# A change to a kernel

A Trainium2 kernel in raw Bass. Each change is traced through the code before it is run; then its result is given, and at the end why.

## The inputs

From the reference program:

~~~python
kernel_name = 'mk_gnn_preln_d1_gnn_r64_40eea1'
~~~

The reference program's inputs, by name, type and shape:

~~~text
x: float32 [100000, 128]
src: int32 [25000]
dst: int32 [25000]
edge_attr_64: float32 [25000, 64]
L0_gnn_msg_w1: float32 [192, 128]
L0_gnn_msg_b1: float32 [128]
L0_gnn_msg_w2: float32 [128, 128]
L0_gnn_msg_b2: float32 [128]
L0_gnn_upd_w1: float32 [256, 128]
L0_gnn_upd_b1: float32 [128]
L0_gnn_upd_w2: float32 [128, 128]
L0_gnn_upd_b2: float32 [128]
~~~

## The kernel

This version passes the check below. Parts that the changes do not touch are left out, as marked.

~~~python
import concourse.bass as bass
from concourse import mybir
from concourse.alu_op_type import AluOpType as ALU
from contextlib import ExitStack
def bass_preln_gnn(
    nc: bass.Bass,
    x: bass.AP,
    src: bass.AP,
    dst: bass.AP,
    edge_attr: bass.AP,
    msg_w1: bass.AP,
    msg_b1: bass.AP,
# ... lines 13 to 19 left out
):
    f32 = mybir.dt.float32
    bf16 = mybir.dt.bfloat16
    i32 = mybir.dt.int32
    ACT = mybir.ActivationFunctionType
    AX = mybir.AxisListType
    NODES, D = x.shape
    EDGES, DE = edge_attr.shape
    EPS = 1e-5
    P = 128
    T = 16
    GN = P * T
    C = 4
    GE = P * C
    Q = T // 4
    G = -(-NODES // GN)
    LAST = G - 1
    R = 4
    QV = 2
    TV = 9
    AHEAD = 2
    assert 2 * DE == P and C == 4 and T == 16 and 8 < TV < 12
    assert G == -(-EDGES // GE) and LAST % R == 0
    NODE_LAST = NODES - GN
    EDGE_LAST = EDGES - GE
    CARRY_LAST = EDGE_LAST - 1 - (LAST - 1) * GE
# ... lines 46 to 51 stand in the diff
    SW = EDGES // SB
    FLAT = 4 * SW + (4 + SB) * GE + 2
    assert SW * SB == EDGES
    ctx = ExitStack()
    with ctx:
        def sb(name, shape, dt=f32):
            return ctx.enter_context(nc.sbuf_tensor(name, shape, dt))
        def ps(name):
            return ctx.enter_context(nc.psum_tensor(name, [P, 512], f32))
        def sem(name):
            return ctx.enter_context(nc.semaphore(name))
        mask_dram = nc.dram_tensor("mask_dram", [G, GE], bf16, kind="Internal").ap()
        src_sorted = nc.dram_tensor("src_sorted", [EDGES, 1], i32, kind="Internal").ap()
        dst_sorted = nc.dram_tensor("dst_sorted", [EDGES, 1], i32, kind="Internal").ap()
        erow_dram = nc.dram_tensor("erow_dram", [G * GE, D], f32, kind="Internal").ap()
        attr_sorted = nc.dram_tensor("attr_sorted", [EDGES, DE], f32, kind="Internal").ap()
        W1a = sb("W1a", [D, D])
# ... lines 69 to 82 stand in the diff
        xin = [sb(f"xin{s}", [P, T, D]) for s in range(R)]
        y = [sb(f"y{s}", [P, T, D]) for s in range(2)]
        hT = [sb(f"hT{s}", [D, 512]) for s in range(2)]
        uT = [sb(f"uT{q}", [D, 4, P]) for q in range(Q)]
        xs = [sb(f"xs{s}", [P, C, D]) for s in range(R)]
        xd = [sb(f"xd{s}", [P, C, D]) for s in range(R)]
        ys = [sb(f"ys{s}", [P, C, D]) for s in range(2)]
        yd = [sb(f"yd{s}", [P, C, D]) for s in range(2)]
        ea = [sb(f"ea{s}", [P, C, DE]) for s in range(2)]
        mask = [sb(f"mask{s}", [P, GE], bf16) for s in range(2)]
        run = [sb(f"run{s}", [D, GE]) for s in range(2)]
        hsT, hdT, eaT = sb("hsT", [D, GE]), sb("hdT", [D, GE]), sb("eaT", [P, 2 * P])
        zT, ueT = sb("zT", [D, GE]), sb("ueT", [D, C, P])
# ... lines 96 to 103 left out
        DEXT = FLAT - GE - 2
        dext = flat[0:G, DEXT:DEXT + GE + 2].bitcast(i32)
        d_prev, d_cur, d_next = dext[:, 0:GE], dext[:, 1:GE + 1], dext[:, 2:GE + 2]
        srow = ueT[0:G, :, :].rearrange("g c p -> g (c p)").bitcast(i32)
        gidx = sb("gidx", [G, 1], i32)
# ... lines 109 to 120 stand in the diff
        skip = sb("skip", [P, 1])
        flags = sb("flags", [1, 2], i32)
        bT = [ps("bT0"), ps("bT1")]
# ... lines 124 to 129 stand in the diff
        s_store = [sem(f"s_store{s}") for s in range(R)]
        s_keep = [sem(f"s_keep{s}") for s in range(R)]
        s_scat = [sem(f"s_scat{s}") for s in range(R)]
        s_late, s_back = sem("s_late"), sem("s_back")
        s_w, s_dext, s_srow, s_mstore = sem("s_w"), sem("s_dext"), sem("s_srow"), sem("s_mstore")
        s_fill, s_ident, s_iota = sem("s_fill"), sem("s_ident"), sem("s_iota")
        s_idc, s_bad = sem("s_idc"), sem("s_bad")
        s_sorted_keys = sem("s_sorted_keys")
        s_flag_ps, s_flag = sem("s_flag_ps"), sem("s_flag")
        s_mrow, s_idf, s_idx_ps, s_idx = sem("s_mrow"), sem("s_idf"), sem("s_idx_ps"), sem("s_idx")
        s_w2t_ps, s_w2t, s_v_ps, s_v = sem("s_w2t_ps"), sem("s_w2t"), sem("s_v_ps"), sem("s_v")
        s_ln = sem("s_ln")
        s_root = sem("s_root")
        s_tiles_stats = sem("s_tiles_stats")
        s_y = sem("s_y")
        s_ye = sem("s_ye")
        s_y2, s_y3 = sem("s_y2"), sem("s_y3")
        v_c2 = sem("v_c2")
        s_c2 = sem("s_c2")
        p_hT, p_ea, p_hs, p_hd = sem("p_hT"), sem("p_ea"), sem("p_hs"), sem("p_hd")
        p_pre, p_z, p_m, p_out, p_oute = (sem(n) for n in ("p_pre", "p_z", "p_m", "p_out", "p_oute"))
# ... lines 151 to 156 stand in the diff
        dst_blk = flat[0:G, 0:SW].bitcast(i32)
        pos_blk = flat[0:G, SW:2 * SW]
        cmp_a, cmp_b = flat[0:G, 2 * SW:3 * SW], flat[0:G, 3 * SW:4 * SW]
        base_f = 4 * SW
        own = flat[0:G, base_f:base_f + GE]
        own_b = flat[0:G, base_f + GE:base_f + 2 * GE]
# ... lines 163 to 168 stand in the diff
        def filled(i, k, slots):
            return (R // slots) * i + k // slots + 1
        def node_rows(t, base):
            return t[bass.ds(base, GN), :].rearrange("(p t) d -> p t d", t=T)
        def attr_rows(t, base):
# ... lines 174 to 183 stand in the diff
        def _(sp):
# ... lines 185 to 201 stand in the diff
                for b in range(SB):
                    if b:
                        sp.wait_ge(r_step, 4 * GE * b)
                    sp.dma_start(dst_blk, dst[b * SW:(b + 1) * SW].partition_broadcast(G)).then_inc(r_blk, 16)
                sp.wait_ge(r_rank, 1)
                def attr_column(c):
                    rest = edge_attr[0:LAST * GE, :].rearrange("(g n) d -> g n d", n=GE)[:, c, :]
                    sp.dma_start(attr_row[0:LAST, :], rest).then_inc(r_row, 16)
                    sp.dma_start(attr_row[LAST:G, :], edge_attr[bass.ds(c + EDGE_LAST, 1), :]).then_inc(r_row, 16)
                attr_column(0)
                with sp.Fori(1, GE) as c:
                    sp.wait_ge(r_scat, c * 48)
                    attr_column(c)
# ... lines 215 to 227 stand in the diff
            def load_edges(g, base, s):
                m = mask_dram[bass.ds(g, 1), :].rearrange("a n -> (a n)")
                sp.dma_start(mask[s][:, :], m.partition_broadcast(P)).then_inc(s_ea[s], 16)
                with sp.If(unsorted != 0):
                    sp.dma_start(ea[s][:, :, :], attr_rows(attr_sorted, base)).then_inc(s_ea[s], 16)
                with sp.If(unsorted == 0):
# ... lines 234 to 236 left out
            def keep_rows(g, s):
                sp.wait_ge(v_oute, g + 1)
                sp.dma_start(erow_dram[bass.ds(g * GE, GE), :].rearrange("(p c) d -> p c d", c=C),
                             xd[s][:, :, :]).then_inc(s_keep[s], 16)
# ... lines 241 to 272 left out
            for k in range(R):
                sp.wait_ge(s_keep[k], 16 * (LAST // R))
                sp.wait_ge(s_store[k], 16 * (LAST // R + Q * (k == 0)))
        @block.gpsimd
        def _(pool):
            def carry_wait(n=0):
                pool.tensor_tensor(out=pad[:, n:n + 1], in0=ident[0:1, 0:1], in1=ident[0:1, 0:1], op=ALU.add)
# ... lines 280 to 291 stand in the diff
                pool.iota(pos_blk, pattern=[[1, SW]], base=0, channel_multiplier=0,
                          allow_small_or_imprecise_dtypes=True).then_inc(r_iota, 1)
                pool.iota(own, pattern=[[1, GE]], base=0, channel_multiplier=0,
                          allow_small_or_imprecise_dtypes=True).then_inc(r_iota, 1)
                pool.wait_ge(r_rank, 1)
                pool.wait_ge(s_srow, 32)
                with pool.Fori(0, GE) as c:
                    pool.wait_ge(r_row, (c + 1) * 32)
                    pool.tensor_copy(rank_col, rank[:, bass.ds(c, 1)]).then_inc(r_col, 1)
                    pool.tensor_copy(src_col, srow[:, bass.ds(c, 1)]).then_inc(r_col, 1)
                    pool.tensor_copy(dst_col, dext[:, bass.ds(c + 1, 1)]).then_inc(r_col, 1)
                    pool.wait_ge(r_col, 3 * (c + 1))
                    carry_wait()
                    off = bass.IndirectOffsetOnAxis(rank_col, 0)
                    pool.indirect_dma_start(attr_sorted, off, attr_row, None).then_inc(r_scat, 16)
                    pool.indirect_dma_start(src_sorted, off, src_col, None).then_inc(r_scat, 16)
# ... lines 308 to 313 stand in the diff
                                            bass.IndirectOffsetOnAxis(in_idx[:, g, n, c:c + 1], 0)).then_inc(s_src[g % R], 16)
            def scatter(g, table):
# ... lines 316 to 326 stand in the diff
                    if old >= 0:
                        pool.wait_ge(s_ye, 2 * old + 1)
                    gather(0, xs[n % R], n)
                    if old >= 0:
# ... lines 331 to 336 stand in the diff
                    scatter(g - 1, row_idx)
            pool.wait_ge(v_oute, G)
            pool.wait_ge(s_store[LAST % R], 16 * (LAST // R + Q))
# ... lines 340 to 352 stand in the diff
                    pool.wait_ge(s_back, 16 * (g + 1))
                    pool.wait_ge(s_oi, g + 1)
                    carry_wait()
                    for c in range(C):
                        pool.indirect_dma_start(out, bass.IndirectOffsetOnAxis(o_idx[:, c:c + 1], 0), xd[0][:, c, :], None,
# ... lines 358 to 371 stand in the diff
                        last.then_inc(s_y3, 1)
            def norm_edges(s, r, js):
                for j in js:
                    t, tile, k = (xs[r], ys, j) if j < C else (xd[r], yd, j - C)
                    last = nc.scalar.activation(tile[s][:, k, :], t[:, k, :], ACT.Identity,
# ... lines 377 to 389 stand in the diff
                nc.scalar.activation(st_root[:, j], st_v[:, j], ACT.Sqrt).then_inc(s_root, 1)
            root(0, slice(0, T))
            act.wait_ge(s_w2t_ps, 1)
# ... lines 393 to 405 stand in the diff
            def evac_u(g, k):
                act.wait_ge(p_pre, Q * g + k + 1)
                nc.scalar.activation(uT[k][:, :, :].rearrange("d c p -> d (c p)"), bP[0][:, :], ACT.Relu,
                                     bias=c1[:, 0:1]).then_inc(a_u, 1)
            def group(i, k):
                g, s = R * i + k, k % 2
                more = not isinstance(g, int) or g < LAST
                act.wait_ge(p_hT, Q * g + 2)
                relu_scaled(hT[1][:, :], bT[1][:, :]).then_inc(a_hT, 1)
                act.wait_ge(p_ea, g + 1)
                nc.scalar.activation(eaT[:, :], bM[:, 0:2 * P], ACT.Copy).then_inc(a_ea, 1)
# ... lines 417 to 437 left out
                nc.scalar.activation(ueT[:, :, :].rearrange("d c p -> d (c p)"), run[s][:, :], ACT.Relu,
                                     bias=c1[:, 0:1]).then_inc(a_ue, 1)
                if more:
                    act.wait_ge(s_ln, LN * (g + 3))
                    norm_edges(1 - s, (k + 1) % R, range(0, C))
                evac_u(g, 3)
                if more:
                    norm_edges(1 - s, (k + 1) % R, range(C, NE))
                    act.wait_ge(p_hT, Q * g + 5)
                    relu_scaled(hT[0][:, :], bT[0][:, :]).then_inc(a_hT, 1)
                    norm_tiles(1 - s, (k + 1) % R, range(TV, T - 4))
            for g in range(G):
# ... lines 450 to 538 stand in the diff
                V_.tensor_tensor(out=st_dif[:, j], in0=st[:, j, 1], in1=st[:, j, 4], op=ALU.subtract).then_inc(s_ln, 1)
                V_.scalar_tensor_tensor(out=st_q[:, j], in0=st[:, j, 2], scalar=float(D) * EPS, in1=st[:, j, 5],
                                        op0=ALU.add, op1=ALU.add).then_inc(s_ln, 1)
                V_.tensor_tensor(out=st_sum[:, j], in0=st[:, j, 1], in1=st[:, j, 4], op=ALU.add).then_inc(s_ln, 1)
                dve.wait_ge(s_ln, n + 1)
                V_.tensor_tensor(out=st_dd[:, j], in0=st_dif[:, j], in1=st_dif[:, j], op=ALU.mult).then_inc(s_ln, 1)
                dve.wait_ge(s_ln, n + 3)
                V_.tensor_scalar(mean[s][:, j], st_sum[:, j], 0.5, None, ALU.mult).then_inc(s_ln, 1)
                dve.wait_ge(s_ln, n + 4)
                V_.scalar_tensor_tensor(out=st_v[:, j], in0=st_dd[:, j], scalar=float(D) / 4, in1=st_q[:, j],
                                        op0=ALU.mult, op1=ALU.add).then_inc(s_ln, 1)
# ... lines 550 to 579 left out
            def norm(g, r, q, start=None):
                s = r % 2
                start = 4 * q if start is None else start
                for k in range(start, min(4 * q + 4, TV)):
                    last = norm_tile(s, r, k)
                last.then_inc(s_y, 1)
            dense_tiles = slice(0, T)
            dve.wait_ge(s_x[0], 16)
            stats(0, range(T)).then_inc(s_tiles_stats, 1)
            ln_variance(0, 0, dense_tiles)
            ln_inverse(0, dense_tiles)
            ln_newton1(0, dense_tiles)
# ... lines 592 to 600 stand in the diff
            ln_variance(1, 0, edge_tiles)
            ln_inverse(1, edge_tiles)
# ... lines 603 to 636 stand in the diff
                    dve.wait_ge(v_c2, g + 1)
                if q >= 2:
                    dve.wait_ge((s_y2, s_y3)[q - 2], g + 1)
                o = xin[r][:, 4 * q:4 * q + 4, :].rearrange("p t d -> p (t d)")
                V_.tensor_tensor(out=o, in0=bO[q % 2][:, :], in1=o, op=ALU.add).then_inc(v_out, 1)
            def group(i, k):
                g, s = R * i + k, k % 2
                more = not isinstance(g, int) or g < LAST
                if more:
                    nxt = (k + 1) % R
                    dve.wait_ge(s_x[nxt], 16 * filled(i, k + 1, R))
                    dve.wait_ge(s_ln, LN * (g + 2))
# ... lines 649 to 669 left out
                if more:
                    ln_rstd(g + 2, 1 - s)
                    wait(dve, p_hT, Q * g)
                    dve.wait_ge(s_ln, LN * (g + 3) - 2)
                    norm_tile(1 - s, (k + 1) % R, 0)
                    ln_starts(g + 2, 1 - s, g + 1)
                    norm_tile(1 - s, (k + 1) % R, 1)
# ... lines 677 to 682 stand in the diff
                    with_c2(g + 1, (k + 1) % R)
                add_out(g, k % R, 2)
                if not more:
                    add_out(g, k % R, 3)
                dve.wait_ge(p_oute, g + 1)
                o = xd[k % R][:, :, :]
# ... lines 689 to 716 stand in the diff
                return last
            def quarter(s, q):
                return [y[s][:, k, :] for k in range(4 * q, 4 * q + 4)]
            def update(g, k, h):
                pe.wait_ge(a_hT, Q * g + k + 1)
# ... lines 722 to 739 stand in the diff
                pe.wait_ge(s_y, (Q - 1) * g + 2)
                wait(pe, a_hT, Q * g)
                pe.wait_ge(s_ea[s], 32 * filled(i, k, 2))
                wait(pe, v_run, g)
                transposed(bT[1], quarter(s, 1)).then_inc(p_hT, 1)
                transposed(bM, [ea[s][:, c:c + 2, :].rearrange("p c d -> p (c d)") for c in range(0, C, 2)]).then_inc(p_ea, 1)
                wait(pe, a_u, Q * g)
                update(g, 0, hT[0])
                pe.wait_ge(s_ye, 2 * g + 1)
                pe.wait_ge(a_hT, Q * g + 1)
                transposed(bT[0], [ys[s][:, c, :] for c in range(C)]).then_inc(p_hs, 1)
                pe.wait_ge(s_y, (Q - 1) * g + 3)
                pe.wait_ge(s_y2, g + 1)
                pe.wait_ge(a_hT, Q * g + 2)
                transposed(bT[1], quarter(s, 2)).then_inc(p_hT, 1)
                pe.wait_ge(a_ea, g + 1)
                wait(pe, a_z, g)
                for h in range(2):
                    mm(bP[1][:, :].rearrange("d (j h p) -> d j h p", j=2, h=2)[:, :, h, :], W1b[h][:, :],
                       eaT[:, :].rearrange("d (j p) -> d j p", j=2), start=h == 0, stop=False)
                pe.wait_ge(a_hs, g + 1)
                mm(bP[1][:, :], W1a[:, :], hsT[:, :], start=False, stop=True).then_inc(p_z, 1)
                pe.wait_ge(a_u, Q * g + 1)
                update(g, 1, hT[1])
                pe.wait_ge(s_ye, 2 * g + 2)
                transposed(bT[0], [yd[s][:, c, :] for c in range(C)]).then_inc(p_hd, 1)
# ... lines 766 to 772 stand in the diff
                pe.wait_ge(a_hd, g + 1)
# ... lines 774 to 779 stand in the diff
                pe.wait_ge(v_out, Q * g + 1)
                bias(bO[0], g)
                pe.wait_ge(a_u, Q * g + 3)
                update(g, 3, hT[1])
                output(bO[0], uT[2], True).then_inc(p_out, 1)
                if more:
                    pe.wait_ge(s_y, (Q - 1) * g + 4)
# ... lines 787 to 792 stand in the diff
                if more:
                    update_edges()
                pe.wait_ge(v_out, Q * g + 2)
                bias(bO[1], g)
                pe.wait_ge(a_u, Q * g + 4)
                output(bO[1], uT[3], True).then_inc(p_out, 1)
# ... lines 799 to 820 left out
~~~

## The check

Each version is built for the chip and then run in the instruction-level simulator with its race detector on. The run must end, and the outputs must be finite and agree with the reference within bounds. A version can fail by a data race, a semaphore race, a deadlock, NaN or inf, wrong values, a read of memory that it has not written, or a refusal by the build. The simulator fills memory that was never written with NaN and refuses most reads of bytes that still belong to an earlier tile.

## Change 1, to the kernel above

~~~diff
--- before.py
+++ after.py
@@ -46,6 +46,8 @@
     FAR = 1 << 20
     SQD = float(D) ** 0.5
     NT = T + 2 * C
+    NB = 65
+    FIRST = 2 * AHEAD * C
     LN = 12
     NE = 6
     SB = 10
@@ -69,14 +71,14 @@
         W1b = [sb(f"W1b{h}", [P, D]) for h in range(2)]
         W2, W2T, U1b, V = sb("W2", [D, D]), sb("W2T", [D, D]), sb("U1b", [D, D]), sb("V", [D, D])
         U1a, U2 = sb("U1a", [D, D]), sb("U2", [D, D])
-        b1, b2, c1 = sb("b1", [D, 1]), sb("b2", [D, 3]), sb("c1", [D, 1])
-        c2 = sb("c2", [3, 2 * D])
-        c2_hi, c2_mid, c2_lo = (sb(n, [3, 2 * D], bf16) for n in ("c2_hi", "c2_mid", "c2_lo"))
-        c2_rest, c2_rest2, c2_sum, c2_sum2 = (sb(n, [3, 2 * D]) for n in ("c2_rest", "c2_rest2", "c2_sum", "c2_sum2"))
+        b1, b2, c1 = sb("b1", [D, 1]), sb("b2", [D, NB]), sb("c1", [D, 1])
+        c2 = sb("c2", [P, 2 * D])
+        c2_hi, c2_mid, c2_lo = (sb(n, [NB, 2 * D], bf16) for n in ("c2_hi", "c2_mid", "c2_lo"))
+        c2_rest, c2_rest2 = (sb(n, [NB, 2 * D]) for n in ("c2_rest", "c2_rest2"))
         c2_parts = sb("c2_parts", [P, 4, D], bf16)
         vb_parts = sb("vb_parts", [P, D], bf16)
         ones_b = sb("ones_b", [P, GE], bf16)
-        c2_rows = sb("c2_rows", [P, D])
+        c2_rows = c2[:, 0:D]
         ident = sb("ident", [P, P])
         ones = sb("ones", [P, P])
         pad = sb("pad", [1, 2])
@@ -109,12 +111,14 @@
         bound = sb("bound", [G, 1])
         lastg = sb("lastg", [G, 1])
         far_flag = sb("far_flag", [G, 1])
-        sf, df, wf = hsT[0:G, :], hdT[0:G, :], zT[0:G, :]
-        same_next, bad, first = (uT[n][0:G, :, :].rearrange("g c p -> g (c p)") for n in range(1, Q))
+        dkey = hdT[0:G, :]
+        raw = run[0][0:FIRST, 0:P].bitcast(i32)
+        rawf = run[0][0:FIRST, P:2 * P]
         bad_sum = sb("bad_sum", [G, 2])
         mrow = sb("mrow", [G, GE], bf16)
         in_idx, out_idx = sb("in_idx", [P, G, 2, C], i32), sb("out_idx", [P, G, C], i32)
         starts = sb("starts", [P, G, C])
+        first_idx = sb("first_idx", [P, 2, AHEAD, C], i32)
         row_idx = sb("row_idx", [P, G, C], i32)
         o_idx = sb("o_idx", [P, C], i32)
         rank_col, src_col, dst_col = (o_idx[0:G, n:n + 1] for n in range(3))
@@ -124,6 +128,7 @@
         bP = [ps("bP0"), ps("bP1")]
         bO = [ps("bO0"), ps("bO1")]
         bM, bE = ps("bM"), ps("bE")
+        late_ps = bE[:, C * G:C * G + 1]
         s_x = [sem(f"s_x{s}") for s in range(R)]
         s_ea = [sem(f"s_ea{s}") for s in range(2)]
         s_src = [sem(f"s_src{s}") for s in range(R)]
@@ -151,6 +156,8 @@
         a_hT, a_ea, a_hs, a_hd, a_u, a_z, a_ue = (sem(n) for n in ("a_hT", "a_ea", "a_hs", "a_hd", "a_u", "a_z", "a_ue"))
         v_run, v_out, v_oute = sem("v_run"), sem("v_out"), sem("v_oute")
         v_init = sem("v_init")
+        s_raw, s_rawf, s_first_ps, s_first = sem("s_raw"), sem("s_rawf"), sem("s_first_ps"), sem("s_first")
+        s_again, s_gathered, s_zero = sem("s_again"), sem("s_gathered"), sem("s_zero")
         r_blk, r_step, r_rank, r_row, r_scat, r_dma = (sem(n) for n in ("r_blk", "r_step", "r_rank", "r_row", "r_scat", "r_dma"))
         r_iota, r_col = sem("r_iota"), sem("r_col")
         s_skip, s_oi = sem("s_skip"), sem("s_oi")
@@ -163,6 +170,7 @@
         part = flat[0:G, base_f + 2 * GE:base_f + 2 * GE + SB * GE].rearrange("p (b c) -> p b c", b=SB)
         rank = flat[0:G, base_f + (2 + SB) * GE:base_f + (3 + SB) * GE].bitcast(i32)
         attr_row = cmp_a[:, 0:DE]
+        sf, df, wf, same_next, bad, first = (part[:, n, :] for n in range(6))
         def wait(eng, s, count):
             if not (isinstance(count, int) and count <= 0):
                 eng.wait_ge(s, count)
@@ -174,10 +182,10 @@
             return t[bass.ds(base, GE), :].rearrange("(c p) d -> p c d", c=C)
         def col(v):
             return v.rearrange("(n a) -> n a", a=1)
-        W_LOADS = 14 * 16
+        W_LOADS = 13 * 16
         def plus_c2(eng, t):
             n = t.shape[1]
-            return eng.tensor_tensor(out=t, in0=t, in1=c2_rows[:, :].rearrange("p (a d) -> p a d", a=1).to_broadcast([P, n, D]),
+            return eng.tensor_tensor(out=t, in0=t, in1=c2_rows.rearrange("p (a d) -> p a d", a=1).to_broadcast([P, n, D]),
                                      op=ALU.add)
         block = ctx.enter_context(nc.Block())
         @block.sync
@@ -185,17 +193,21 @@
             def load_x(base, s):
                 sp.dma_start(xin[s][:, :, :], node_rows(x, base)).then_inc(s_x[s], 16)
             def load_keys(d):
-                mid = bass.AP(tensor=d.tensor, offset=d.offset + GE - 1, ap=[[GE, LAST - 1], [1, GE + 2]])
-                sp.dma_start(dext[1:LAST, :], mid).then_inc(s_dext, 16)
+                for a, b in ((1, 33), (33, LAST)):
+                    mid = bass.AP(tensor=d.tensor, offset=d.offset + a * GE - 1, ap=[[GE, b - a], [1, GE + 2]])
+                    sp.dma_start(dext[a:b, :], mid).then_inc(s_dext, 16)
                 sp.dma_start(dext[0:1, 1:GE + 2], d[0:GE + 1].rearrange("(a n) -> a n", a=1)).then_inc(s_dext, 16)
                 sp.dma_start(dext[LAST:G, 0:GE + 1], d[EDGE_LAST - 1:EDGES].rearrange("(a n) -> a n", a=1)).then_inc(s_dext, 16)
             def load_src(v):
                 sp.dma_start(srow[0:LAST, :], v[0:LAST * GE].rearrange("(g n) -> g n", n=GE)).then_inc(s_srow, 16)
                 sp.dma_start(srow[LAST:G, :], v[EDGE_LAST:EDGES].rearrange("(g n) -> g n", n=GE)).then_inc(s_srow, 16)
+            for n, d in enumerate((src, dst)):
+                sp.dma_start(raw[n * AHEAD * C:(n + 1) * AHEAD * C, :],
+                             d[0:AHEAD * GE].rearrange("(m p) -> m p", p=P)).then_inc(s_raw, 16)
             sp.wait_ge(s_fill, 2)
             load_keys(dst)
+            load_x(0, 0)
             load_src(src)
-            load_x(0, 0)
             sp.wait_ge(s_flag, 1)
             unsorted = sp.value_load(flags[0:1, 0:1])
             with sp.If(unsorted != 0):
@@ -215,13 +227,16 @@
                 sp.wait_ge(r_scat, GE * 48)
                 load_keys(dst_sorted.rearrange("n a -> (n a)"))
                 load_src(src_sorted.rearrange("n a -> (n a)"))
-                sp.wait_ge(s_dext, 96)
+                sp.wait_ge(s_dext, 128)
                 sp.wait_ge(s_srow, 64)
-            sp.wait_ge(s_dext, 48)
+            sp.wait_ge(s_dext, 64)
             sp.wait_ge(s_srow, 32)
             sp.sem_inc(s_sorted_keys, 1)
             load_x(GN, 1)
             load_x(2 * GN, 2)
+            with sp.If(unsorted != 0):
+                sp.wait_ge(s_again, AHEAD * 2 * C * 16)
+            sp.sem_inc(s_gathered, 1)
             sp.wait_ge(s_mrow, 1)
             sp.dma_start(mask_dram, mrow[:, :]).then_inc(s_mstore, 16)
             sp.wait_ge(s_mstore, 16)
@@ -280,12 +295,40 @@
             pool.memset(dext[:, 0:1], -1).then_inc(s_fill, 1)
             pool.memset(dext[:, GE + 1:GE + 2], FAR).then_inc(s_fill, 1)
             pool.iota(gidx[:, :], pattern=[[0, 1]], base=0, channel_multiplier=1).then_inc(s_iota, 1)
+            pool.memset(b2[:, :], 0.0).then_inc(s_zero, 1)
             pool.memset(ident[:, :], 0.0).then_inc(s_ident, 1)
             pool.memset(ones[:, :], 1.0).then_inc(s_ident, 1)
             pool.wait_ge(s_ident, 2)
             pool.affine_select(out=ident[:, :], in_=ident[:, :], compare_op=ALU.not_equal, fill=1.0,
                                base=0, pattern=[[-1, P]], channel_multiplier=1).then_inc(s_ident, 1)
             pool.wait_ge(s_ident, 3)
+            def first_gather(g):
+                for n, t in enumerate((xs[g], xd[g])):
+                    for c in range(C):
+                        pool.indirect_dma_start(t[:, c, :], None, x,
+                                                bass.IndirectOffsetOnAxis(first_idx[:, n, g, c:c + 1], 0)).then_inc(s_src[g], 16)
+            def split_biases():
+                pool.wait_ge(s_w, W_LOADS)
+                pool.wait_ge(s_v, 2)
+                pool.wait_ge(v_init, 6)
+                pool.tensor_copy(c2_hi[:, :], c2[0:NB, :]).then_inc(s_c2, 1)
+                pool.wait_ge(s_c2, 1)
+                pool.tensor_tensor(out=c2_rest[:, :], in0=c2[0:NB, :], in1=c2_hi[:, :], op=ALU.subtract).then_inc(s_c2, 1)
+                pool.wait_ge(s_c2, 2)
+                pool.tensor_copy(c2_mid[:, :], c2_rest[:, :]).then_inc(s_c2, 1)
+                pool.wait_ge(s_c2, 3)
+                pool.tensor_tensor(out=c2_rest2[:, :], in0=c2_rest[:, :], in1=c2_mid[:, :], op=ALU.subtract).then_inc(s_c2, 1)
+                pool.wait_ge(s_c2, 4)
+                pool.tensor_copy(c2_lo[:, :], c2_rest2[:, :]).then_inc(s_c2, 1)
+                pool.wait_ge(s_c2, 5)
+                for row, t in ((0, c2_hi), (32, c2_mid), (64, c2_lo)):
+                    pool.tensor_copy(vb_parts[row:row + 1, :], t[row:row + 1, D:2 * D]).then_inc(s_c2, 1)
+                    pool.tensor_copy(c2_parts[row:row + 1, :, :], t[row:row + 1, 0:D].rearrange("p (a d) -> p a d", a=1)
+                                     .to_broadcast([1, 4, D])).then_inc(s_c2, 1)
+            pool.wait_ge(s_first, 1)
+            first_gather(0)
+            split_biases()
+            first_gather(1)
             pool.wait_ge(s_flag, 1)
             unsorted = pool.value_load(flags[0:1, 0:1])
             with pool.If(unsorted != 0):
@@ -308,6 +351,13 @@
                     pool.indirect_dma_start(dst_sorted, off, dst_col, None).then_inc(r_scat, 16)
                     pool.wait_ge(r_scat, (c + 1) * 48)
                     carry_wait(1)
+                pool.wait_ge(s_idx, 3)
+                for g in range(AHEAD):
+                    pool.wait_ge(s_src[g], 2 * C * 16)
+                    for n, t in enumerate((xs[g], xd[g])):
+                        for c in range(C):
+                            pool.indirect_dma_start(t[:, c, :], None, x,
+                                                    bass.IndirectOffsetOnAxis(in_idx[:, g, n, c:c + 1], 0)).then_inc(s_again, 16)
             def gather(n, t, g):
                 for c in range(C):
                     pool.indirect_dma_start(t[:, c, :], None, x,
@@ -316,11 +366,7 @@
                 for c in range(C):
                     pool.indirect_dma_start(out, bass.IndirectOffsetOnAxis(table[:, g, c:c + 1], 0), xd[g % R][:, c, :], None,
                                             bounds_check=NODES - 1, oob_is_err=False).then_inc(s_scat[g % R], 16)
-            pool.wait_ge(s_idx, 2)
-            for g in range(AHEAD):
-                gather(0, xs[g % R], g)
-                gather(1, xd[g % R], g)
-            pool.wait_ge(s_idx, 5)
+            pool.wait_ge(s_idx, 3)
             for g in range(G):
                 n, old = g + AHEAD, g + AHEAD - R
                 if n < G:
@@ -331,6 +377,10 @@
                         pool.wait_ge(s_scat[n % R], 16 * C * (old // R + 1))
                         pool.wait_ge(s_keep[n % R], 16 * (old // R + 1))
                     gather(1, xd[n % R], n)
+                if g == 1:
+                    pool.wait_ge(s_idx, 5)
+                    pool.wait_ge(s_flag, 2)
+                    late = pool.value_load(flags[0:1, 1:2])
                 if g > 0:
                     pool.wait_ge(v_oute, g)
                     pool.wait_ge(s_store[(g - 1) % R], 16 * ((g - 1) // R + 1))
@@ -340,13 +390,10 @@
             for k in range(R):
                 pool.wait_ge(s_scat[k], 16 * C * (LAST // R))
             scatter(LAST, out_idx)
-            for k in range(R):
-                pool.wait_ge(s_scat[k], 16 * C * (LAST // R + (k == 0)))
-            pool.wait_ge(s_flag, 2)
-            late = pool.value_load(flags[0:1, 1:2])
             with pool.If(late != 0):
                 for k in range(R):
                     pool.wait_ge(s_keep[k], 16 * (LAST // R))
+                    pool.wait_ge(s_scat[k], 16 * C * (LAST // R + (k == 0)))
                 with pool.Fori(0, LAST) as g:
                     pool.tensor_copy(o_idx[:, :], out_idx[:, g, :]).then_inc(s_oi, 1)
                     pool.dma_start(xd[0][:, :, :], erow_dram[bass.ds(g * GE, GE), :].rearrange("(p c) d -> p c d", c=C)).then_inc(s_back, 16)
@@ -358,14 +405,18 @@
                                                 bounds_check=NODES - 1, oob_is_err=False).then_inc(s_late, 16)
                     pool.wait_ge(s_late, 16 * C * (g + 1))
                     carry_wait(1)
+            for k in range(R):
+                pool.wait_ge(s_scat[k], 16 * C * (LAST // R + (k == 0)))
         @block.scalar
         def _(act):
             def relu_scaled(o, i):
                 return nc.scalar.activation(o, i, ACT.Relu, scale=SQD)
-            def norm_tiles(s, r, js):
+            def norm_tiles(s, r, js, first=False):
                 for j in js:
                     last = nc.scalar.activation(y[s][:, j, :], xin[r][:, j, :], ACT.Identity,
                                                 scale=rstd[s][:, j:j + 1], bias=shift[s][:, j:j + 1])
+                    if first and j in (3, 7, TV - 1):
+                        last.then_inc(s_y, 1)
                     if j == 3 * T // 4 - 1:
                         last.then_inc(s_y2, 1)
                     if j == T - 1:
@@ -377,13 +428,12 @@
                                                 scale=rstd[s][:, T + j:T + j + 1], bias=shift[s][:, T + j:T + j + 1])
                     if k == C - 1:
                         last.then_inc(s_ye, 1)
-            act.wait_ge(s_dext, 48)
-            act.wait_ge(v_init, 4)
-            for t, v in ((W2[:, :], msg_w2), (U1b[:, :], upd_w1[D:2 * D, :]), (b2[:, 0:1], col(msg_b2)), (b2[:, 1:2], col(msg_b2)),
-                         (b2[:, 2:3], col(msg_b2)), (b1[:, :], col(msg_b1)), (c1[:, :], col(upd_b1)),
+            act.wait_ge(s_zero, 1)
+            act.wait_ge(v_init, 2)
+            for t, v in ((W2[:, :], msg_w2), (U1b[:, :], upd_w1[D:2 * D, :]), (b2[:, 0:1], col(msg_b2)), (b2[:, 32:33], col(msg_b2)),
+                         (b2[:, 64:65], col(msg_b2)), (U1a[:, :], upd_w1[0:D, :]), (c1[:, :], col(upd_b1)),
                          (W1a[:, :], msg_w1[0:D, :]), (W1b[0][0:DE, :], msg_w1[D:D + DE, :]), (W1b[1][DE:P, :], msg_w1[D:D + DE, :]),
-                         (U1a[:, :], upd_w1[0:D, :]), (U2[:, :], upd_w2),
-                         (c2[:, 0:D], upd_b2.partition_broadcast(3)), (c2_rows[:, :], upd_b2.partition_broadcast(P))):
+                         (b1[:, :], col(msg_b1)), (U2[:, :], upd_w2), (c2[:, 0:D], upd_b2.partition_broadcast(P))):
                 act.dma_start(t, v).then_inc(s_w, 16)
             def root(chain, j=slice(0, NT)):
                 act.wait_ge(s_ln, LN * chain + 6)
@@ -393,13 +443,14 @@
             nc.scalar.activation(W2T[:, :], bM[:, 0:D], ACT.Copy).then_inc(s_w2t, 1)
             act.wait_ge(s_v_ps, 1)
             nc.scalar.activation(V[:, :], bE[:, 0:D], ACT.Copy).then_inc(s_v, 1)
-            nc.scalar.activation(c2[:, D:2 * D], bE[0:3, D:2 * D], ACT.Copy).then_inc(s_v, 1)
+            nc.scalar.activation(c2[0:NB, D:2 * D], bE[0:NB, D:2 * D], ACT.Copy).then_inc(s_v, 1)
             act.wait_ge(s_v, 2)
             act.wait_ge(s_w, W_LOADS)
+            act.wait_ge(s_ln, LN)
+            norm_tiles(0, 0, range(0, T // 2), True)
             act.wait_ge(p_hT, 1)
             relu_scaled(hT[0][:, :], bT[0][:, :]).then_inc(a_hT, 1)
-            act.wait_ge(s_ln, LN)
-            norm_tiles(0, 0, range(TV, T - 4))
+            norm_tiles(0, 0, range(T // 2, T - 4), True)
             root(1, slice(T, NT))
             act.wait_ge(s_ln, 2 * LN)
             norm_edges(0, 0, range(NE))
@@ -450,89 +501,29 @@
                 group(g // R, g % R)
         @block.vector
         def _(dve):
-            nc.vector.memset(run[1][:, :], 0.0).then_inc(v_init, 1)
-            nc.vector.memset(ones_b[:, :], 1.0).then_inc(v_init, 1)
             for h in range(2):
                 nc.vector.memset(W1b[h][:, :], 0.0).then_inc(v_init, 1)
+            nc.vector.memset(ones_b[:, :], 1.0).then_inc(v_init, 1)
+            nc.vector.memset(vb_parts[:, :], 0.0).then_inc(v_init, 1)
+            dve.wait_ge(s_raw, 32)
+            nc.vector.tensor_copy(rawf, raw).then_inc(s_rawf, 1)
             nc.vector.memset(c2_parts[:, :, :], 0.0).then_inc(v_init, 1)
-            nc.vector.memset(vb_parts[:, :], 0.0).then_inc(v_init, 1)
+            dve.wait_ge(s_first_ps, 1)
+            nc.vector.tensor_copy(first_idx[:, :, :, :].rearrange("p n g c -> p (n g c)"), bT[1][:, 0:FIRST]).then_inc(s_first, 1)
+            nc.vector.memset(run[1][:, :], 0.0).then_inc(v_init, 1)
             def stats(r, js):
                 for j in js:
                     t, k = (xin[r], j) if j < T else (xs[r], j - T) if j < T + C else (xd[r], j - T - C)
                     last = nc.vector.bn_stats(st[:, j, :], t[:, k, :])
                 return last
-            dve.wait_ge(s_dext, 48)
+            dve.wait_ge(s_dext, 64)
             dve.wait_ge(s_fill, 2)
             nc.vector.tensor_tensor(out=bad, in0=d_cur, in1=d_next, op=ALU.is_gt).then_inc(s_idc, 1)
             dve.wait_ge(s_idc, 1)
             nc.vector.reduce_sum(bad_sum[:, 0:1], bad, axis=AX.X).then_inc(s_bad, 1)
             dve.wait_ge(s_flag_ps, 1)
             nc.vector.tensor_copy(flags[0:1, 0:1], bE[0:1, 0:1]).then_inc(s_flag, 1)
-            dve.wait_ge(s_flag, 1)
-            unsorted = dve.value_load(flags[0:1, 0:1])
-            with dve.If(unsorted != 0):
-                dve.wait_ge(r_iota, 2)
-                dve.wait_ge(s_iota, 1)
-                nc.vector.tensor_copy(df[:, :], d_cur).then_inc(r_dma, 1)
-                nc.vector.tensor_scalar(bound[:, :], gidx[:, :], float(GE), float(EDGE_LAST), ALU.mult, ALU.min).then_inc(r_dma, 1)
-                dve.wait_ge(r_dma, 2)
-                nc.vector.tensor_scalar(own, own, bound[:, 0:1], None, ALU.add).then_inc(r_dma, 1)
-                dve.wait_ge(r_dma, 3)
-                for b in range(SB):
-                    dve.wait_ge(r_blk, 16 * (b + 1))
-                    nc.vector.tensor_scalar(own_b, own, float(b * SW), None, ALU.subtract).then_inc(r_dma, 1)
-                    dve.wait_ge(r_dma, b + 4)
-                    def count_column(c):
-                        n = c * 4 + b * 4 * GE
-                        wait(dve, r_step, n)
-                        nc.vector.tensor_scalar(cmp_a, dst_blk, df[:, bass.ds(c, 1)], 32768.0, ALU.subtract, ALU.mult).then_inc(r_step, 1)
-                        dve.wait_ge(r_step, n + 1)
-                        nc.vector.scalar_tensor_tensor(out=cmp_b, in0=cmp_a, scalar=own_b[:, bass.ds(c, 1)], in1=pos_blk,
-                                                       op0=ALU.subtract, op1=ALU.add).then_inc(r_step, 1)
-                        dve.wait_ge(r_step, n + 2)
-                        nc.vector.tensor_scalar(cmp_a, cmp_b, 0.0, None, ALU.is_lt).then_inc(r_step, 1)
-                        dve.wait_ge(r_step, n + 3)
-                        nc.vector.reduce_sum(part[:, b, bass.ds(c, 1)], cmp_a, axis=AX.X).then_inc(r_step, 1)
-                    count_column(0)
-                    with dve.Fori(1, GE) as c:
-                        count_column(c)
-                    dve.wait_ge(r_step, (b + 1) * 4 * GE)
-                nc.vector.reduce_sum(own_b, part.rearrange("p b c -> p c b"), axis=AX.X).then_inc(r_dma, 1)
-                dve.wait_ge(r_dma, SB + 4)
-                nc.vector.tensor_copy(rank, own_b).then_inc(r_rank, 1)
-            dve.wait_ge(s_sorted_keys, 1)
-            dve.wait_ge(s_iota, 1)
             V_ = nc.vector
-            V_.tensor_copy(sf[:, :], srow[:, :]).then_inc(s_idf, 1)
-            V_.tensor_copy(df[:, :], d_cur).then_inc(s_idf, 1)
-            V_.tensor_tensor(out=same_next, in0=d_cur, in1=d_next, op=ALU.is_equal).then_inc(s_idc, 1)
-            V_.tensor_tensor(out=mrow[:, :], in0=d_cur, in1=d_prev, op=ALU.is_equal).then_inc(s_mrow, 1)
-            def index_table(n, t, bank):
-                dve.wait_ge(s_idx_ps, n + 1)
-                V_.tensor_copy(t.rearrange("p g c -> p c g"),
-                               bank[:, 0:C * G].rearrange("p (c g) -> p c g", c=C)).then_inc(s_idx, 1)
-            index_table(0, in_idx[:, :, 0, :], bT[0])
-            index_table(1, in_idx[:, :, 1, :], bT[1])
-            V_.tensor_scalar(bound[:, :], gidx[:, :], float(GN), float(GN), ALU.mult, ALU.add).then_inc(s_idc, 1)
-            V_.tensor_scalar(lastg[:, :], gidx[:, :], float(LAST), float(FAR), ALU.is_equal, ALU.mult).then_inc(s_idc, 1)
-            dve.wait_ge(s_idc, 4)
-            V_.tensor_scalar(bound[:, :], bound[:, :], float(NODE_LAST), lastg[:, 0:1], ALU.min, ALU.add).then_inc(s_idc, 1)
-            dve.wait_ge(s_idf, 2)
-            V_.scalar_tensor_tensor(out=wf[:, :], in0=same_next, scalar=float(FAR), in1=df[:, :],
-                                    op0=ALU.mult, op1=ALU.add).then_inc(s_idf, 1)
-            V_.tensor_tensor(out=first, in0=d_cur, in1=d_prev, op=ALU.not_equal).then_inc(s_idf, 1)
-            dve.wait_ge(s_idc, 5)
-            V_.tensor_scalar(bad, df[:, :], bound[:, 0:1], None, ALU.is_ge).then_inc(s_idc, 1)
-            dve.wait_ge(s_idc, 6)
-            V_.reduce_sum(bad_sum[:, 1:2], bad, axis=AX.X).then_inc(s_bad, 1)
-            index_table(2, out_idx[:, :, :], bP[0])
-            index_table(3, starts[:, :, :], bP[1])
-            dve.wait_ge(s_flag_ps, 2)
-            V_.tensor_copy(flags[0:1, 1:2], bO[1][0:1, 0:1]).then_inc(s_flag, 1)
-            V_.tensor_scalar(skip[:, :], bO[1][:, 0:1], 1.0, float(FAR), ALU.min, ALU.mult).then_inc(s_skip, 1)
-            dve.wait_ge(s_skip, 1)
-            V_.tensor_scalar(row_idx[:, :, :].rearrange("p g c -> p c g"),
-                             bP[0][:, 0:C * G].rearrange("p (c g) -> p c g", c=C), skip[:, 0:1], None, ALU.add).then_inc(s_idx, 1)
             def ln_variance(chain, s, j=slice(0, NT)):
                 n = LN * chain
                 dve.wait_ge(s_tiles_stats, 1 if j.stop == T else 2 * chain)
@@ -592,9 +583,52 @@
             ln_newton2(0, dense_tiles)
             ln_rstd(0, 0, dense_tiles, 2)
             ln_shift(0, 0, dense_tiles)
-            dve.wait_ge(s_ln, LN - 1)
-            for q in range(Q - 1):
-                norm(0, 0, q)
+            dve.wait_ge(s_flag, 1)
+            unsorted = dve.value_load(flags[0:1, 0:1])
+            with dve.If(unsorted != 0):
+                dve.wait_ge(r_iota, 2)
+                dve.wait_ge(s_iota, 1)
+                nc.vector.tensor_copy(dkey, d_cur).then_inc(r_dma, 1)
+                nc.vector.tensor_scalar(bound[:, :], gidx[:, :], float(GE), float(EDGE_LAST), ALU.mult, ALU.min).then_inc(r_dma, 1)
+                dve.wait_ge(r_dma, 2)
+                nc.vector.tensor_scalar(own, own, bound[:, 0:1], None, ALU.add).then_inc(r_dma, 1)
+                dve.wait_ge(r_dma, 3)
+                for b in range(SB):
+                    dve.wait_ge(r_blk, 16 * (b + 1))
+                    nc.vector.tensor_scalar(own_b, own, float(b * SW), None, ALU.subtract).then_inc(r_dma, 1)
+                    dve.wait_ge(r_dma, b + 4)
+                    def count_column(c):
+                        n = c * 4 + b * 4 * GE
+                        wait(dve, r_step, n)
+                        nc.vector.tensor_scalar(cmp_a, dst_blk, dkey[:, bass.ds(c, 1)], 32768.0, ALU.subtract, ALU.mult).then_inc(r_step, 1)
+                        dve.wait_ge(r_step, n + 1)
+                        nc.vector.scalar_tensor_tensor(out=cmp_b, in0=cmp_a, scalar=own_b[:, bass.ds(c, 1)], in1=pos_blk,
+                                                       op0=ALU.subtract, op1=ALU.add).then_inc(r_step, 1)
+                        dve.wait_ge(r_step, n + 2)
+                        nc.vector.tensor_scalar(cmp_a, cmp_b, 0.0, None, ALU.is_lt).then_inc(r_step, 1)
+                        dve.wait_ge(r_step, n + 3)
+                        nc.vector.reduce_sum(part[:, b, bass.ds(c, 1)], cmp_a, axis=AX.X).then_inc(r_step, 1)
+                    count_column(0)
+                    with dve.Fori(1, GE) as c:
+                        count_column(c)
+                    dve.wait_ge(r_step, (b + 1) * 4 * GE)
+                nc.vector.reduce_sum(own_b, part.rearrange("p b c -> p c b"), axis=AX.X).then_inc(r_dma, 1)
+                dve.wait_ge(r_dma, SB + 4)
+                nc.vector.tensor_copy(rank, own_b).then_inc(r_rank, 1)
+            dve.wait_ge(s_sorted_keys, 1)
+            dve.wait_ge(s_iota, 1)
+            def index_table(n, t, bank):
+                dve.wait_ge(s_idx_ps, n + 1)
+                V_.tensor_copy(t.rearrange("p g c -> p c g"),
+                               bank[:, 0:C * G].rearrange("p (c g) -> p c g", c=C)).then_inc(s_idx, 1)
+            V_.tensor_tensor(out=first, in0=d_cur, in1=d_prev, op=ALU.not_equal).then_inc(s_idf, 1)
+            V_.tensor_copy(sf, srow[:, :]).then_inc(s_idf, 1)
+            V_.tensor_copy(df, d_cur).then_inc(s_idf, 1)
+            V_.tensor_tensor(out=mrow[:, :], in0=d_cur, in1=d_prev, op=ALU.is_equal).then_inc(s_mrow, 1)
+            index_table(0, starts[:, :, :], bM)
+            index_table(1, in_idx[:, :, 0, :], bO[0])
+            index_table(2, in_idx[:, :, 1, :], bO[1])
+            dve.wait_ge(s_gathered, 1)
             dve.wait_ge(s_src[0], 2 * C * 16)
             edge_tiles = slice(T, NT)
             stats(0, range(T, NT)).then_inc(s_tiles_stats, 1)
@@ -603,34 +637,30 @@
             ln_newton1(1, edge_tiles)
             ln_newton2(1, edge_tiles)
             ln_rstd(1, 0, edge_tiles)
-            dve.wait_ge(s_idx, 4)
+            dve.wait_ge(s_idx, 1)
             ln_starts(1, 0, 0)
             ln_shift(1, 0, edge_tiles)
-            dve.wait_ge(s_w, W_LOADS)
-            dve.wait_ge(s_v, 2)
-            dve.wait_ge(s_ident, 2)
-            V_.tensor_copy(c2_hi[:, :], c2[:, :]).then_inc(s_c2, 1)
-            dve.wait_ge(s_c2, 1)
-            V_.tensor_tensor(out=c2_rest[:, :], in0=c2[:, :], in1=c2_hi[:, :], op=ALU.subtract).then_inc(s_c2, 1)
-            dve.wait_ge(s_c2, 2)
-            V_.tensor_copy(c2_mid[:, :], c2_rest[:, :]).then_inc(s_c2, 1)
-            dve.wait_ge(s_c2, 3)
-            V_.tensor_tensor(out=c2_rest2[:, :], in0=c2_rest[:, :], in1=c2_mid[:, :], op=ALU.subtract).then_inc(s_c2, 1)
-            dve.wait_ge(s_c2, 4)
-            V_.tensor_copy(c2_lo[:, :], c2_rest2[:, :]).then_inc(s_c2, 1)
-            dve.wait_ge(s_ident, 3)
-            V_.tensor_scalar(c2_sum[:, :], c2_hi[:, :], ident[0:3, 0:1], None, ALU.mult).then_inc(s_c2, 1)
-            dve.wait_ge(s_c2, 6)
-            V_.scalar_tensor_tensor(out=c2_sum2[:, :], in0=c2_mid[:, :], scalar=ident[0:3, 1:2], in1=c2_sum[:, :],
-                                    op0=ALU.mult, op1=ALU.add).then_inc(s_c2, 1)
-            dve.wait_ge(s_c2, 7)
-            dve.wait_ge(v_init, 6)
-            for n in range(5):
-                t, half = (vb_parts[0:3, :], slice(D, 2 * D)) if n == 4 else (c2_parts[0:3, n, :], slice(0, D))
-                last = V_.scalar_tensor_tensor(out=t, in0=c2_lo[:, half], scalar=ident[0:3, 2:3],
-                                               in1=c2_sum2[:, half], op0=ALU.mult, op1=ALU.add)
-            last.then_inc(s_c2, 1)
+            V_.tensor_tensor(out=same_next, in0=d_cur, in1=d_next, op=ALU.is_equal).then_inc(s_idc, 1)
+            V_.tensor_scalar(bound[:, :], gidx[:, :], float(GN), float(GN), ALU.mult, ALU.add).then_inc(s_idc, 1)
+            V_.tensor_scalar(lastg[:, :], gidx[:, :], float(LAST), float(FAR), ALU.is_equal, ALU.mult).then_inc(s_idc, 1)
+            dve.wait_ge(s_idc, 4)
+            V_.tensor_scalar(bound[:, :], bound[:, :], float(NODE_LAST), lastg[:, 0:1], ALU.min, ALU.add).then_inc(s_idc, 1)
+            dve.wait_ge(s_idf, 3)
+            V_.scalar_tensor_tensor(out=wf, in0=same_next, scalar=float(FAR), in1=df,
+                                    op0=ALU.mult, op1=ALU.add).then_inc(s_idf, 1)
+            dve.wait_ge(s_idc, 5)
+            V_.tensor_scalar(bad, df, bound[:, 0:1], None, ALU.is_ge).then_inc(s_idc, 1)
+            dve.wait_ge(s_idc, 6)
+            V_.reduce_sum(bad_sum[:, 1:2], bad, axis=AX.X).then_inc(s_bad, 1)
             with_c2(0, 0)
+            def scatter_tables():
+                index_table(3, out_idx[:, :, :], bE)
+                dve.wait_ge(s_flag_ps, 2)
+                V_.tensor_copy(flags[0:1, 1:2], late_ps[0:1, :]).then_inc(s_flag, 1)
+                V_.tensor_scalar(skip[:, :], late_ps, 1.0, float(FAR), ALU.min, ALU.mult).then_inc(s_skip, 1)
+                dve.wait_ge(s_skip, 1)
+                V_.tensor_scalar(row_idx[:, :, :].rearrange("p g c -> p c g"),
+                                 bE[:, 0:C * G].rearrange("p (c g) -> p c g", c=C), skip[:, 0:1], None, ALU.add).then_inc(s_idx, 1)
             def add_out(g, r, q):
                 dve.wait_ge(p_out, Q * g + q + 1)
                 if q == 0:
@@ -677,6 +707,8 @@
                     ln_shift(g + 2, 1 - s)
                     norm(g + 1, (k + 1) % R, 0, 2)
                 add_out(g, k % R, 1)
+                if g == 0:
+                    scatter_tables()
                 if more:
                     norm(g + 1, (k + 1) % R, 1)
                     norm(g + 1, (k + 1) % R, 2)
@@ -689,28 +721,28 @@
                 V_.tensor_tensor(out=o, in0=bE[:, :].rearrange("p (c d) -> p c d", c=C), in1=o, op=ALU.add).then_inc(v_oute, 1)
                 if more:
                     add_out(g, k % R, 3)
-            dve.wait_ge(v_init, 1)
+            dve.wait_ge(v_init, 6)
             for g in range(G):
                 group(g // R, g % R)
         @block.tensor
         def _(pe):
             mm = nc.tensor.matmul
             pe.wait_ge(s_ident, 3)
+            pe.wait_ge(s_rawf, 1)
+            nc.tensor.transpose(bT[1][:, 0:FIRST], rawf, ident[0:FIRST, 0:FIRST]).then_inc(s_first_ps, 1)
             pe.wait_ge(s_bad, 1)
             mm(bE[0:1, 0:1], bad_sum[:, 0:1], ones[0:G, 0:1], start=True, stop=True).then_inc(s_flag_ps, 1)
-            for n, (t, bank) in enumerate(((sf, bT[0]), (df, bT[1]), (wf, bP[0]), (first, bP[1]))):
-                pe.wait_ge(s_idf, n + 1)
-                for c in range(C):
-                    last = nc.tensor.transpose(bank[:, c * G:(c + 1) * G], t[:, c * P:(c + 1) * P], ident[0:G, 0:G])
-                last.then_inc(s_idx_ps, 1)
-            pe.wait_ge(s_bad, 2)
-            mm(bO[1][:, 0:1], ones[0:G, :], bad_sum[:, 1:2], start=True, stop=True).then_inc(s_flag_ps, 1)
             pe.wait_ge(s_w, W_LOADS)
             nc.tensor.transpose(bM[:, 0:D], W2[:, :], ident[:, :]).then_inc(s_w2t_ps, 1)
             pe.wait_ge(s_w2t, 1)
             pe.wait_ge(s_flag, 1)
             mm(bE[:, 0:D], W2T[:, :], U1b[:, :], start=True, stop=True)
-            mm(bE[0:3, D:2 * D], b2[:, :], U1b[:, :], start=True, stop=True).then_inc(s_v_ps, 1)
+            mm(bE[0:NB, D:2 * D], b2[:, :], U1b[:, :], start=True, stop=True).then_inc(s_v_ps, 1)
+            def index_columns(n, t, bank):
+                pe.wait_ge(s_idf, n + 1)
+                for c in range(C):
+                    last = nc.tensor.transpose(bank[:, c * G:(c + 1) * G], t[:, c * P:(c + 1) * P], ident[0:G, 0:G])
+                last.then_inc(s_idx_ps, 1)
             def transposed(bank, tiles):
                 for k, t in enumerate(tiles):
                     last = nc.tensor.transpose(bank[:, k * P:(k + 1) * P], t, ident[:, :])
@@ -722,18 +754,21 @@
                 mm(bP[0][:, :], U1a[:, :], h[:, :], start=True, stop=True).then_inc(p_pre, 1)
             def bias(bank, g):
                 if isinstance(g, int) and g == 0:
-                    pe.wait_ge(s_c2, 8)
-                    pe.wait_ge(v_init, 2)
+                    pe.wait_ge(s_c2, 11)
+                    pe.wait_ge(v_init, 3)
                 mm(bank[:, :], ones_b[:, 0:P], c2_parts[:, :, :].rearrange("n a d -> n (a d)"), start=True, stop=False)
             def output(bank, u, biased):
                 for c in range(4):
                     last = mm(bank[:, c * D:(c + 1) * D], u[:, c, :], U2[:, :], start=not biased, stop=not biased or c == 3)
                 return last
-            pe.wait_ge(s_idx, 5)
             pe.wait_ge(s_y, 1)
             transposed(bT[0], quarter(0, 0)).then_inc(p_hT, 1)
+            index_columns(0, first, bM)
+            index_columns(1, sf, bO[0])
+            index_columns(2, df, bO[1])
+            pe.wait_ge(s_first, 1)
             pe.wait_ge(s_v, 2)
-            pe.wait_ge(s_flag, 2)
+            pe.wait_ge(s_idx, 3)
             def group(i, k):
                 g, s = R * i + k, k % 2
                 more = not isinstance(g, int) or g < LAST
@@ -766,7 +801,7 @@
                 wait(pe, v_out, Q * g)
                 output(bO[0], uT[0], False).then_inc(p_out, 1)
                 if isinstance(g, int) and g == 0:
-                    pe.wait_ge(s_c2, 8)
+                    pe.wait_ge(s_c2, 11)
                 mm(bM[:, :], vb_parts[:, :], ones_b[:, :], start=True, stop=False)
                 pe.wait_ge(a_z, g + 1)
                 mm(bM[:, :], V[:, :], zT[:, :], start=False, stop=False)
@@ -774,6 +809,10 @@
                 mm(bM[:, :], U1a[:, :], hdT[:, :], start=False, stop=True).then_inc(p_m, 1)
                 pe.wait_ge(a_u, Q * g + 2)
                 update(g, 2, hT[0])
+                if g == 0:
+                    index_columns(3, wf, bE)
+                    pe.wait_ge(s_bad, 2)
+                    mm(late_ps, ones[0:G, :], bad_sum[:, 1:2], start=True, stop=True).then_inc(s_flag_ps, 1)
                 pe.wait_ge(s_y3, g + 1)
                 transposed(bT[1], quarter(s, 3)).then_inc(p_hT, 1)
                 output(bO[1], uT[1], False).then_inc(p_out, 1)
@@ -787,6 +826,8 @@
                     transposed(bT[0], quarter(1 - s, 0)).then_inc(p_hT, 1)
                 def update_edges():
                     wait(pe, v_oute, g)
+                    if g == 0:
+                        pe.wait_ge(s_idx, 5)
                     bias(bE, g)
                     pe.wait_ge(a_ue, g + 1)
                     output(bE, ueT, True).then_inc(p_oute, 1)
~~~

### Trace

1. The hunks, in order.
 - Constants NB=65 and FIRST=2·2·4=16.
 - b2 becomes [D,65]. c2 becomes [P,2D] and c2_rows a slice of it. The splits take 65 rows and c2_sum/c2_sum2 go.
 - raw/rawf sit in run[0], dkey in hdT, first_idx is new, late_ps is column C*G of bE, and seven semaphores are added.
 - sf, df, wf, same_next, bad and first move into `part`. W_LOADS becomes 13·16.
 - SP: raw loads, load_keys in four DMAs, load_x(0,0) earlier, s_again and s_gathered.
 - Pool: b2 memset, first_gather, split_biases, regather when unsorted, late read at g==1, s_scat waits moved.
 - ACT: new load list; it norms tiles 0..11 of group 0 and increments s_y.
 - DVE: reordered prologue, sort block after chain 0, scatter_tables in group 0.
 - PE: first transpose, tables in bM/bO[0]/bO[1] and later bE, new wait counts.

2. First indices. Raw row n·8+m holds `d[0:AHEAD*GE]` as (m p), so for n=1, g=1, c=3 it is row 15, edges 896..1023 of dst. The DVE copy waits `s_raw, 32`; PE waits s_rawf and transposes [16,128] into bT[1][:,0:16] with ident[0:16,0:16]. The copy views first_idx as (n g c), the row order. Group g, column c then starts at edge 512g+128c, matching `(c p)` in attr_rows. Pool waits `s_first, 1`. PE waits `s_first, 1` before group 0 rewrites bT[1]. DVE waited s_first_ps, so later writes of run[0] by DVE follow the read of rawf. Closed.

3. Loads and counts. The ACT list has W2, U1b, b2 three times, U1a, c1, W1a, W1b twice, b1, U2, c2: 13. v_init 1 and 2 are now the W1b memsets, matching `act.wait_ge(v_init, 2)`. b2 is zeroed first, by s_zero. v_init 3 is ones_b, 4 vb_parts, 5 c2_parts, 6 run[1]; PE waits 3 for ones_b. load_keys raises s_dext by 64, and by 128 after the reload; the waits say 64 and 128.

4. Bias split. b2 columns 0, 32, 64 hold msg_b2 and the rest zero, so the product writes 65 rows of bE with the value in those three. ACT copies all 65 into c2[0:NB, D:2D], and the DMA fills c2[:, 0:D] on every partition, so nothing unwritten is read. Pool waits s_w, s_v 2 and v_init 6, and each dependent step waits s_c2 1..5. Six row copies bring s_c2 to 11, the value PE waits for. Rows 0, 32, 64 give hi, mid, lo, and the memsets make the other rows zero. Every operand is SBUF, so Pool may take them; the row copies start and end on the same partition. The Trainium skill warns that consecutive Pool instructions do not synchronise the Q7 cores; the s_c2 waits cover each dependent pair.

5. DVE dropped `s_w, W_LOADS` before with_c2(0,0), which presumably reads c2_rows. Is the DMA still ordered before it? `index_table(0, ...)` waits s_idx_ps 1, and PE issued that transpose after `pe.wait_ge(s_w, W_LOADS)`. Closed.

6. s_y now has two incrementing engines. ACT gives 1, 2, 3 at tiles 3, 7, 8; DVE gives 4 onward in group 0. Can DVE's come before ACT's third? ACT's tile 8 precedes root(1) and norm_edges in a strict FIFO. PE passed s_y 1 from ACT, then needs 2 and 3. DVE's edge chain 1 reads st_root from root(1); the waiting line in ln_inverse is left out, but that helper must wait s_root to read the root. The first DVE increment comes after chain 2 inside group 0, later still. Tile 11 alone increments s_y2. Ordered on the printed structure.

7. Table banks. PE sends first to bM, sf to bO[0], df to bO[1]; the counts are s_idf 1, 2, 3 and DVE issues first, sf, df in that order. bM's W2 transpose was evacuated before `s_w2t, 1`. All three are read before `pe.wait_ge(s_idx, 3)` opens group 0. starts is s_idx 1, which ln_starts waits for; in_idx is complete at 3, which Pool waits for.

8. bE in group 0. wf goes to columns 0..4G-1 and late_ps to 4G; bE's V data left before `s_v, 2`. PE raises s_idx_ps to 4 and then runs the late_ps matmul. Can `index_table(3, ..., bE)` read while that matmul writes the same bank, which the Trainium skill's PSUM page calls a collision? Its own wait, s_idx_ps 4, permits it. But scatter_tables follows `add_out(g, k % R, 1)`, which waits p_out 2. On PE, p_out 2 comes from `output(bO[1], uT[1], False)`, after the late_ps matmul in program order. Matmuls complete in program order by the tensor engine page of the Trainium skill, so both bE writes are done. The suspicion closes. The next writer, bias(bE,0), waits `s_idx, 5`, the last bE read. start=True on late_ps clears only bits, and nothing accumulates there.

9. Waiting cycle at g=0. PE reaches update_edges needing s_idx 5; DVE needs p_out 2, issued earlier by PE. s_idf 4 and s_bad 2 come from DVE before its loop. Pool issues gather(3) before waiting s_idx 5 at g==1, and xs[1]/xd[1] came from first_gather(1). DVE never waits on a Pool step behind that point in group 0. No cycle.

10. Waiting cycle in the prologue. Pool's split needs s_v, ACT gives s_v after root(0), and root(0) needs chain 0 on DVE, which precedes the sort block; load_x(0,0) precedes SP's flag wait. If unsorted, DVE then waits r_iota from Pool, which by then is past the split. Regather needs s_idx 3; DVE and PE reach it from s_sorted_keys, p_hT 1 and ACT's s_y 1, none of which needs s_gathered. SP waits 2·2·4·16=256 on s_again and then increments s_gathered, which DVE awaits before stats. Regather waits s_src[g] 128 first, so writes to xs and xd do not overlap. No cycle.

11. Moved temporaries. `part` has ten 512-wide slots and six are used. The early `bad` is finished (s_bad, then s_flag_ps) before the sort block writes part, and the sort block's last read of part precedes r_rank, so new writes follow. s_idc runs 1, then same_next 2, bound 3, lastg 4, bound 5, bad 6; waits at 4, 5, 6 agree. wf waits s_idf 3. What else flat might share lies in left-out lines. srow in ueT is copied before s_idx 2, ahead of ACT's ueT write in group 0.

12. Tail. The late branch now waits s_scat itself before overwriting xd[0], and the final s_scat waits follow the If. `late` is read after `s_flag, 2`, before its use. Space falls: 2 KiB of c2_sum pairs and 512 B of c2_rows go, while b2 adds 248 B and first_idx 64 B.

13. Nothing printed fails. The riskiest new access is the read of bE by index_table(3) beside the late_ps matmul, closed by p_out 2 in add_out(0,·,1). The remaining doubt is the left-out definition of flat and the group body. The forecast is a pass.

Verdict before the run: it passes the check (chance of passing: 82 in 100).

### Result

The version failed with a data race.

~~~text
RaceCondition: Serialization hazard (Pool instruction with Q7 core 2 reading SBUF partitions 32-47 then Pool instruction with Q7 core 0 reading SBUF partitions 32-47): the earlier instruction completes at semaphore $106 >= 128 and engine Pool has only waited for $106 >= 0 when the current instruction issues; two Q7 cores both reading, or both writing, the same 16 SBUF partitions at the same time can corrupt data and hang the Pool engine (seen on trn2 hardware). Make the Pool engine wait for the earlier instruction's completion before it issues the current one.
Earlier instruction:
I-571 :  PL DMACopy out=[dt.float32@xd0_set+384:[[512, 128], [1, 128]]] in=[dt.float32@in_x_dram_set:[[128, 100000], [1, 128]], dt.int32@first_idx_set+11:[[16, 128], [1, 1]], R[Pool_last_index_569]] queue=qPoolDynamic mode=Copy oob_is_err=True cce_op=AluOpType.bypass single_packet=False ant_dge_precooked=False  update:S[s_src0]+=16
Current instruction:
I-587 :  PL TensorCopy out=[dt.bfloat16@vb_parts_set+4096:[[128, 1], [1, 128]]] in=[dt.bfloat16@c2_mid_set+8320:[[256, 1], [1, 128]]]  update:S[s_c2]++1
~~~

## Trying a fix

The message pairs I-571, the last DMA of `first_gather(0)` (`xd0` at 384 is column 3; `first_idx` at 11 is n=1, g=0, c=3), with I-587, the `vb_parts` copy of row 32 (4096 = 32·128; `c2_mid` at 32·256+128). Q7 cores count from an operand's start partition, so core 0 serves partition 32 there, while core 2 may still read indices on 32-47. The change puts `split_biases()` after that gather without a Pool wait on `s_src[0]`. This repair supplies `s_src[0]` at 2·4·16 = 128 before the row copies. Row 64 has the same conflict, with core 4. The reverse case follows: `first_gather(1)` reads indices behind row copies waited only to `s_c2` 5, so it needs 11. Waiting just before the copies leaves the five same-core split steps alone.

~~~diff
--- before.py
+++ after.py
@@ -322,4 +322,5 @@
                 pool.tensor_copy(c2_lo[:, :], c2_rest2[:, :]).then_inc(s_c2, 1)
                 pool.wait_ge(s_c2, 5)
+                pool.wait_ge(s_src[0], 2 * C * 16)
                 for row, t in ((0, c2_hi), (32, c2_mid), (64, c2_lo)):
                     pool.tensor_copy(vb_parts[row:row + 1, :], t[row:row + 1, D:2 * D]).then_inc(s_c2, 1)
@@ -329,4 +330,5 @@
             first_gather(0)
             split_biases()
+            pool.wait_ge(s_c2, 11)
             first_gather(1)
             pool.wait_ge(s_flag, 1)
~~~

Both orders of gather and offset row copy now have a Pool wait between them. Eight gathers give exactly 128, five split steps plus six copies give 11, and no producer needs Pool to go further, so no cycle appears. No memory is added. The remaining risk is a fault hidden behind the first one: the earlier `gidx` iota or `b2` memset judged against row 32, the two-engine `s_y`, or a left-out line. A pass is likelier than not. Chance of passing: 77 in 100.

The patched version passed the check.

The run confirms that the version passes with both waits; it was not run on a chip, and neither wait was tested alone. Both follow from the rule, so the patch cures the fault. It gives up overlap: the row copies wait for the first gather to complete, and `first_gather(1)` waits for that gather and all six copies. The change itself stays whole, with the split on Pool.

## Why change 1 failed

The rule comes from the message: two Q7 cores may not both read, or both write, the same 16 partitions at once. Sharing no data does not exempt a pair, and the waits on `s_w`, `s_v`, `v_init` and `s_c2` say nothing about the gather.

Before the change DVE did this split, so no Q7 core took part in it. A chip could be harmed: the hazard is real on trn2 and can corrupt data or hang Pool.

The trace in hindsight. Step 4 went wrong. It held that "the s_c2 waits cover each dependent pair" and found the row copies legal because they "start and end on the same partition". It tested only data dependence within the split. It never set the copies beside their neighbours on Pool, nor asked which core serves an operand starting at 32 or 64. The printed order `first_gather(0)`, `split_biases()`, `first_gather(1)` was enough to raise both questions.

Step 13 therefore ranked the wrong access as riskiest, the `bE` read, and its "Nothing printed fails" was false, since both sides of the reported pair are printed. The recounts hold: 13 loads, `s_dext` 64, `s_c2` 11, `s_again` 256, and the byte sums of step 12.

To carry over. When compute moves to Pool, check every operand that starts off partition 0 against the unfinished Pool instructions before and after it, even where they share no data: a pair needs a completion wait if two different Q7 cores would both read, or both write, the same 16 partitions.
